# Hand-synchronised fused kernel: cross-attention and 4-bit FFN with LoRA, software-pipelined over five engines in 32 slots per block of four batches

A Trainium2 kernel in raw Bass, reviewed for correctness before it was run.

## The reference

~~~python
import numpy as np
import jax
import jax.numpy as jnp
def _softmax(x, axis=-1):
    return jax.nn.softmax(x, axis=axis)
def _gelu(x):
    return jax.nn.gelu(x, approximate=True)
def _silu(x):
    return jax.nn.silu(x)
def _sigmoid(x):
    return jax.nn.sigmoid(x)
def _layernorm(x, axis=-1, eps=1e-05):
    m = jnp.mean(x, axis=axis, keepdims=True)
    v = jnp.var(x, axis=axis, keepdims=True)
    return (x - m) / jnp.sqrt(v + eps)
def _scatter_add(tgt, idx, src, axis=0):
    return tgt.at[idx].add(src)
def _segment_sum(src, seg, n):
    return jax.ops.segment_sum(src, seg, n)
kernel_name = 'mk_xattn_ffn_d1_seqx_r4_ef840a'
def setup_inputs(seed: int=0):
    np.random.seed(seed)
    _w = jnp.asarray
    def _rec_inputs():
        import jax
        import jax.numpy as jnp
        _rk = jax.random.key(seed)
        x = 7.22e-05 + 1 * jax.random.normal(jax.random.fold_in(_rk, 1), (16, 128, 512), jnp.float32)
        _lenS = 128 - jax.random.randint(jax.random.fold_in(_rk, 7), (16,), 0, max(1, 128 // 4) + 1, jnp.int32)
        _lenS2 = 128 - jax.random.randint(jax.random.fold_in(_rk, 8), (16,), 0, max(1, 128 // 4) + 1, jnp.int32)
        _ctx_512P = jax.random.normal(jax.random.fold_in(_rk, 11), (16, 16, 128), jnp.float32)
        _ctx_512c = jax.random.dirichlet(jax.random.fold_in(_rk, 511), 0.3 * jnp.ones((16,), jnp.float32), (16, 128))
        _ctx_512t = jnp.einsum('bsk,bkd->bsd', _ctx_512c, _ctx_512P)
        _ctx_512t = _ctx_512t * jax.lax.rsqrt(jnp.mean(jnp.square(_ctx_512t)) + 1e-12) * 0.953939
        ctx_512 = -0.000514642 + 1.00011 * (_ctx_512t + 0.3 * jax.random.normal(jax.random.fold_in(_rk, 611), (16, 128, 128), jnp.float32))
        return (x, ctx_512)
    x, ctx_512 = _rec_inputs()
    def _L0_xattn_setup():
        import jax, jax.numpy as jnp
        import numpy as np
        N_HEADS = 16
        N_KV_HEADS = 4
        ROPE_THETA = 10000.0
        EPS = 1e-05
        def _rms_norm(x, w):
            var = jnp.mean(x * x, axis=-1, keepdims=True)
            return x * jax.lax.rsqrt(var + EPS) * w
        def _rope_sin_cos(T, head_dim, dtype):
            inv_freq = 1.0 / ROPE_THETA ** (jnp.arange(0, head_dim, 2, dtype=jnp.float32) / head_dim)
            t = jnp.arange(T, dtype=jnp.float32)
            freqs = jnp.outer(t, inv_freq)
            emb = jnp.concatenate([freqs, freqs], -1)
            return (jnp.sin(emb).astype(dtype)[None, None], jnp.cos(emb).astype(dtype)[None, None])
        def _rotate_half(x):
            h = x.shape[-1] // 2
            x1, x2 = (x[..., :h], x[..., h:])
            return jnp.concatenate([-x2, x1], axis=-1)
        key = jax.random.key(seed)
        ks = jax.random.split(key, 6)
        B, T, C = (2, 512, 512)
        Ckv = C // N_HEADS * N_KV_HEADS
        return {'q': jax.random.normal(ks[0], (B, T, C), jnp.float32), 'k': jax.random.normal(ks[1], (B, T, Ckv), jnp.float32), 'v': jax.random.normal(ks[2], (B, T, Ckv), jnp.float32), 'q_norm_w': jnp.ones((C,), jnp.float32), 'k_norm_w': jnp.ones((Ckv,), jnp.float32), 'w_out': jax.random.normal(ks[3], (C, C), jnp.float32) * C ** (-0.5)}
    _L0_xattn_all = _L0_xattn_setup()
    _L0_xattn_in = {k: v for k, v in _L0_xattn_all.items() if k in ('q_norm_w', 'k_norm_w', 'w_out')}
    del _L0_xattn_all
    def _L0_ffn_setup():
        import jax, jax.numpy as jnp
        import numpy as np
        BLOCK = 64
        def dequant4bit(q, scale):
            return (q.astype(jnp.float32) - 7.5) * jnp.repeat(scale, BLOCK, axis=1)
        key = jax.random.key(seed)
        ks = jax.random.split(key, 11)
        B, S, D, H, R = (4, 512, 512, 2048, 16)
        return {'x1': jax.random.normal(ks[0], (B, S, D), jnp.float32), 'w_up_q': jax.random.randint(ks[1], (H, D), 0, 16, dtype=jnp.int32), 'w_up_scale': jax.random.uniform(ks[2], (H, D // BLOCK), jnp.float32) * 0.02, 'b_up': jax.random.normal(ks[3], (H,), jnp.float32) * 0.01, 'w_up_lora_a': jax.random.normal(ks[4], (D, R), jnp.float32) * 0.02, 'w_up_lora_b': jax.random.normal(ks[5], (R, H), jnp.float32) * 0.02, 'w_down_q': jax.random.randint(ks[6], (D, H), 0, 16, dtype=jnp.int32), 'w_down_scale': jax.random.uniform(ks[7], (D, H // BLOCK), jnp.float32) * 0.02, 'b_down': jax.random.normal(ks[8], (D,), jnp.float32) * 0.01, 'w_down_lora_a': jax.random.normal(ks[9], (H, R), jnp.float32) * 0.02, 'w_down_lora_b': jax.random.normal(ks[10], (R, D), jnp.float32) * 0.02}
    _L0_ffn_all = _L0_ffn_setup()
    _L0_ffn_in = {k: v for k, v in _L0_ffn_all.items() if k in ('w_up_q', 'w_up_scale', 'b_up', 'w_up_lora_a', 'w_up_lora_b', 'w_down_q', 'w_down_scale', 'b_down', 'w_down_lora_a', 'w_down_lora_b')}
    del _L0_ffn_all
    return {'x': x, 'ctx_512': ctx_512, 'L0_xattn_q_norm_w': _L0_xattn_in['q_norm_w'], 'L0_xattn_k_norm_w': _L0_xattn_in['k_norm_w'], 'L0_xattn_w_out': _L0_xattn_in['w_out'], 'L0_ffn_w_up_q': _L0_ffn_in['w_up_q'], 'L0_ffn_w_up_scale': _L0_ffn_in['w_up_scale'], 'L0_ffn_b_up': _L0_ffn_in['b_up'], 'L0_ffn_w_up_lora_a': _L0_ffn_in['w_up_lora_a'], 'L0_ffn_w_up_lora_b': _L0_ffn_in['w_up_lora_b'], 'L0_ffn_w_down_q': _L0_ffn_in['w_down_q'], 'L0_ffn_w_down_scale': _L0_ffn_in['w_down_scale'], 'L0_ffn_b_down': _L0_ffn_in['b_down'], 'L0_ffn_w_down_lora_a': _L0_ffn_in['w_down_lora_a'], 'L0_ffn_w_down_lora_b': _L0_ffn_in['w_down_lora_b']}
def reference(x, ctx_512, L0_xattn_q_norm_w, L0_xattn_k_norm_w, L0_xattn_w_out, L0_ffn_w_up_q, L0_ffn_w_up_scale, L0_ffn_b_up, L0_ffn_w_up_lora_a, L0_ffn_w_up_lora_b, L0_ffn_w_down_q, L0_ffn_w_down_scale, L0_ffn_b_down, L0_ffn_w_down_lora_a, L0_ffn_w_down_lora_b):
    import jax
    import jax.numpy as jnp
    def _L0_xattn_ref(q, k, v, q_norm_w, k_norm_w, w_out):
        import jax, jax.numpy as jnp
        import numpy as np
        N_HEADS = 16
        N_KV_HEADS = 4
        ROPE_THETA = 10000.0
        EPS = 1e-05
        def _rms_norm(x, w):
            var = jnp.mean(x * x, axis=-1, keepdims=True)
            return x * jax.lax.rsqrt(var + EPS) * w
        def _rope_sin_cos(T, head_dim, dtype):
            inv_freq = 1.0 / ROPE_THETA ** (jnp.arange(0, head_dim, 2, dtype=jnp.float32) / head_dim)
            t = jnp.arange(T, dtype=jnp.float32)
            freqs = jnp.outer(t, inv_freq)
            emb = jnp.concatenate([freqs, freqs], -1)
            return (jnp.sin(emb).astype(dtype)[None, None], jnp.cos(emb).astype(dtype)[None, None])
        def _rotate_half(x):
            h = x.shape[-1] // 2
            x1, x2 = (x[..., :h], x[..., h:])
            return jnp.concatenate([-x2, x1], axis=-1)
        B, T, C = q.shape
        hd = C // N_HEADS
        g = N_HEADS // N_KV_HEADS
        q = _rms_norm(q, q_norm_w)
        k = _rms_norm(k, k_norm_w)
        q = q.reshape(B, T, N_HEADS, hd).transpose(0, 2, 1, 3)
        k = k.reshape(B, T, N_KV_HEADS, hd).transpose(0, 2, 1, 3)
        v = v.reshape(B, T, N_KV_HEADS, hd).transpose(0, 2, 1, 3)
        sin, cos = _rope_sin_cos(T, hd, q.dtype)
        q = q * cos + _rotate_half(q) * sin
        k = k * cos + _rotate_half(k) * sin
        qg = q.reshape(B, N_KV_HEADS, g, T, hd)
        scale = 1.0 / jnp.sqrt(jnp.asarray(hd, q.dtype))
        scores = jnp.einsum('bgnqd,bgkd->bgnqk', qg, k) * scale
        causal = jnp.tril(jnp.ones((T, T), bool))
        scores = jnp.where(causal, scores, jnp.asarray(-1e+30, scores.dtype))
        attn = jax.nn.softmax(scores, axis=-1)
        out = jnp.einsum('bgnqk,bgkd->bgnqd', attn, v)
        out = out.reshape(B, N_HEADS, T, hd).transpose(0, 2, 1, 3).reshape(B, T, C)
        return out @ w_out.T
    def _L0_ffn_ref(x1, w_up_q, w_up_scale, b_up, w_up_lora_a, w_up_lora_b, w_down_q, w_down_scale, b_down, w_down_lora_a, w_down_lora_b):
        import jax, jax.numpy as jnp
        import numpy as np
        BLOCK = 64
        def dequant4bit(q, scale):
            return (q.astype(jnp.float32) - 7.5) * jnp.repeat(scale, BLOCK, axis=1)
        w_up = dequant4bit(w_up_q, w_up_scale).T
        y1 = x1 @ w_up + b_up + x1 @ w_up_lora_a @ w_up_lora_b
        x2 = jax.nn.relu(y1)
        w_down = dequant4bit(w_down_q, w_down_scale).T
        y2 = x2 @ w_down + b_down + x2 @ w_down_lora_a @ w_down_lora_b
        return y2
    x = x + _L0_xattn_ref(_layernorm(x, axis=-1), ctx_512, ctx_512, L0_xattn_q_norm_w, L0_xattn_k_norm_w, L0_xattn_w_out)
    x = x + _L0_ffn_ref(_layernorm(x, axis=-1), L0_ffn_w_up_q, L0_ffn_w_up_scale, L0_ffn_b_up, L0_ffn_w_up_lora_a, L0_ffn_w_up_lora_b, L0_ffn_w_down_q, L0_ffn_w_down_scale, L0_ffn_b_down, L0_ffn_w_down_lora_a, L0_ffn_w_down_lora_b)
    return x
_drawn_inputs = setup_inputs
def setup_inputs(seed=0):
    import zlib
    import numpy as np
    out = dict(_drawn_inputs(seed))
    spreads = {'L0_xattn_q_norm_w': (1.0, 0.2), 'L0_xattn_k_norm_w': (1.0, 0.2)}
    factors = {'L0_ffn_b_up': 7.881, 'L0_ffn_b_down': 8.0}
    for name, (base, spread) in spreads.items():
        noise = np.random.default_rng([zlib.crc32(name.encode()), seed]).standard_normal(out[name].shape)
        drawn = base * np.exp(spread * noise) if base else spread * noise
        out[name] = jnp.asarray(drawn.astype(out[name].dtype))
    for name, factor in factors.items():
        out[name] = (out[name] * factor).astype(out[name].dtype)
    return out
~~~

## The kernel

A first version; none has passed the check yet.

The kernel runs the whole layer in raw Bass: combined layernorm and RMS norm, RoPE, grouped causal attention, output projection, second layernorm, and a dequantised FFN with its LoRA product folded into the weights. Sixteen batches go in four blocks, and attention of block i+1 shares 32 slots with the feed-forward of block i; during block 0 those slots prepare the weights instead. Precision is kept by splitting operands into high and low parts (F32R for scores and projection, F16 with power-of-two scaling for the FFN) and summing three products. Every cross-engine dependence, and every same-engine one outside PE, is carried by a counting semaphore.

~~~python
from contextlib import ExitStack
import concourse.bass as bass
import numpy as np
from concourse import mybir
F32 = mybir.dt.float32
F32R = mybir.dt.float32r
F16 = mybir.dt.float16
I32 = mybir.dt.int32
ALU = mybir.AluOpType
ACT = mybir.ActivationFunctionType
AXX = mybir.AxisListType.X
P = 128
EPS = 1e-5
XN_SCALE = 1024.0
W_TOP, X2_TOP = 2.0 ** 13, 2.0 ** 14
BIG = 1e30
BPB = 4
SLOTS = 32
BASE = (0, 6, 12, 19)
R_STATS, R_CENTRE, R_ROPE, R_TURN = 0, 1, 2, 3
R_SCORES = (4, 5)
R_PT = (7, 8)
R_PV, R_PROJ, R_NORM2 = 9, 10, 11
TURN2 = (17, 19, 26, 31)
def build(nc, x, ctx, qw, kw, wo, wuq, wus, bu, wua, wub, wdq, wds, bd, wda, wdb,
          cos_t, sin_t, causal, ident_d, out):
    B, T, C = x.shape
    CK = ctx.shape[2]
    HD, NG = 32, 4
    NN = C // HD // NG
    H = wuq.shape[0]
    R = wua.shape[1]
    KC, HC = C // P, H // P
    NBLK = B // BPB
    QB = 64
    SC = float(np.float32(1.0) / np.sqrt(np.float32(HD)))
    assert T == P and CK == P and NBLK == 4 and HC == 16 and KC == 4 and NN == 4
    with ExitStack() as es:
        def sb(name, shape, dt=F32):
            return es.enter_context(nc.sbuf_tensor(name, shape, dt))
        def sem(name):
            return es.enter_context(nc.semaphore(name))
        wu_hi, wu_lo = sb("wu_hi", [P, KC, H], F16), sb("wu_lo", [P, KC, H], F16)
        wd_hi, wd_lo = sb("wd_hi", [P, HC, C], F16), sb("wd_lo", [P, HC, C], F16)
        wo_hi, wo_lo = sb("wo_hi", [P, NN, C], F32R), sb("wo_lo", [P, NN, C], F32R)
        xnT_hi, xnT_lo = sb("xnT_hi", [P, KC, BPB * P], F16), sb("xnT_lo", [P, KC, BPB * P], F16)
        big = sb("big", [P, 8192])
        x2_hi = big[:, 0:4096].bitcast(F16).rearrange("p (h t) -> p h t", h=HC)
        x2_lo = big[:, 4096:8192].bitcast(F16).rearrange("p (h t) -> p h t", h=HC)
        stage = big[:, 0:4096].rearrange("p (b j c) -> p b j c", b=2, j=4)
        stage_i = big[:, 0:4096].bitcast(I32).rearrange("p (b j c) -> p b j c", b=2, j=4)
        b_up_lora = big[0:R, 4096:6144]
        a_dnT = big[0:R, 6144:8192]
        a_upT, b_dn_lora = sb("a_upT", [R, C]), sb("b_dn_lora", [R, C])
        relu = sb("relu", [P, 2, BPB * P])
        xt = sb("xt", [P, BPB, C])
        x1 = sb("x1", [P, BPB, C])
        y = sb("y", [P, BPB, C])
        kvt = sb("kvt", [P, BPB, CK])
        cw, sw = sb("cw", [P, C]), sb("sw", [P, C])
        cwk, swk = sb("cwk", [P, CK]), sb("swk", [P, CK])
        mask, ident = sb("mask", [P, P]), sb("ident", [P, P])
        cos_s, sin_s = sb("cos_s", [P, HD]), sb("sin_s", [P, HD])
        bd_bc = sb("bd_bc", [P, C])
        xc = sb("xc", [P, C])
        t_cos, t_sin, q = sb("t_cos", [P, C]), sb("t_sin", [P, C]), sb("q", [P, C])
        k_cos, k_sin, k_sum, k = (sb(s, [P, CK]) for s in ("k_cos", "k_sin", "k_sum", "k"))
        sq_junk = sb("sq_junk", [P, CK])
        qT_hi, qT_lo = sb("qT_hi", [P, NN, P], F32R), sb("qT_lo", [P, NN, P], F32R)
        kD_hi, kD_lo = sb("kD_hi", [P, NG, P], F32R), sb("kD_lo", [P, NG, P], F32R)
        pr = sb("pr", [P, NN, NG, P])
        prT = sb("prT", [P, NG, NN, P])
        a_nat = prT[:, 0, 0:3, :].rearrange("p a b -> p (a b)")[:, 0:(KC + HC) * R]
        oT_hi, oT_lo = sb("oT_hi", [P, NN, P], F32R), sb("oT_lo", [P, NN, P], F32R)
        xn2 = sb("xn2", [P, 2, C])
        stats, stats2 = sb("stats", [P, 2, 6]), sb("stats2", [P, 2, 6])
        spare = sb("spare", [P, 1])
        mv, mv2 = sb("mv", [P, 2, 2]), sb("mv2", [P, 2, 2])
        ssq = sb("ssq", [P, 2])
        arg, inv = sb("arg", [P, 2, 2]), sb("inv", [P, 2, 2])
        arg2, inv2 = sb("arg2", [P, 2]), sb("inv2", [P, 2])
        minus_half = sb("minus_half", [P, 2])
        nmax = sb("nmax", [P, 2, NN * NG])
        rsum, rinv = sb("rsum", [P, 2, NN * NG]), sb("rinv", [P, 2, NN * NG])
        s_up, s_dn = sb("s_up", [P, HC, C // QB]), sb("s_dn", [P, KC, H // QB])
        b_up = sb("b_up", [P, HC])
        tops, tops_all = sb("tops", [P, 8]), sb("tops_all", [P, 8])
        tmp = sb("tmp", [P, 16])
        kap = sb("kap", [P, 4])
        su, sd = sb("su", [P, 1]), sb("sd", [P, 1])
        def bank(name):
            return es.enter_context(nc.psum_tensor(name, [P, 512], F32))
        ff = [bank("ff0"), bank("ff1")]
        sbk = [bank("sb0"), bank("sb1")]
        tb = [bank("tb0"), bank("tb1")]
        pvb, prb = bank("pvb"), bank("prb")
        norm_w_in = sem("norm_w_in")
        consts_in, scales_in, wout_in = sem("consts_in"), sem("scales_in"), sem("wout_in")
        wq_in = [sem("wq_in0"), sem("wq_in1")]
        x_in = [sem(f"x_in{i}") for i in range(BPB)]
        kv_in = [sem(f"kv_in{i}") for i in range(BPB)]
        y_out = [sem(f"y_out{i}") for i in range(BPB)]
        tops_zero, tops_ready, tops_reduced = sem("tops_zero"), sem("tops_ready"), sem("tops_reduced")
        scale_steps, scales_ready = sem("scale_steps"), sem("scales_ready")
        tables_ready, pool_consts, diag_zero = sem("tables_ready"), sem("pool_consts"), sem("diag_zero")
        a_turned, a_copied = sem("a_turned"), sem("a_copied")
        wo_ordered = sem("wo_ordered")
        wo_turned, wo_high, wo_low = sem("wo_turned"), sem("wo_high"), sem("wo_low")
        deq_v, deq_g, deq_g1 = sem("deq_v"), sem("deq_g"), sem("deq_g1")
        w_turned, w_high, w_low = sem("w_turned"), sem("w_high"), sem("w_low")
        x_stats, x_moments, ctx_sq = sem("x_stats"), sem("x_moments"), sem("ctx_sq")
        norm_args, norms = sem("norm_args"), sem("norms")
        x_centred, q_cos, q_sin, q_ready = sem("x_centred"), sem("q_cos"), sem("q_sin"), sem("q_ready")
        k_parts, k_summed, k_ready = sem("k_parts"), sem("k_summed"), sem("k_ready")
        q_turned, k_turned = sem("q_turned"), sem("k_turned")
        q_high, q_low, k_high, k_low = sem("q_high"), sem("q_low"), sem("k_high"), sem("k_low")
        scores, masked, row_max = sem("scores"), sem("masked"), sem("row_max")
        exps, inv_sums, probs = sem("exps"), sem("inv_sums"), sem("probs")
        probs_turned, probsT = sem("probs_turned"), sem("probsT")
        heads_out, o_high, o_low = sem("heads_out"), sem("o_high"), sem("o_low")
        projected, x1_ready = sem("projected"), sem("x1_ready")
        x1_stats, x1_moments, arg2_ready, norm2 = sem("x1_stats"), sem("x1_moments"), sem("arg2_ready"), sem("norm2")
        xn2_ready, xn2_turned, xn_high, xn_low = sem("xn2_ready"), sem("xn2_turned"), sem("xn_high"), sem("xn_low")
        up_done, relu_done, x2_high, x2_low = sem("up_done"), sem("relu_done"), sem("x2_high"), sem("x2_low")
        down_done, down_read, y_base = sem("down_done"), sem("down_read"), sem("y_base")
        wuq_v = wuq.rearrange("(g j p) c -> g p j c", p=P, j=4)
        wdq_v = wdq.rearrange("(j p) (g c) -> g p j c", p=P, c=512)
        out_v = out
        wo_nat = y
        def after(eng, s, value):
            if not isinstance(value, int) or value > 0:
                eng.wait_ge(s, value)
        def halves(v, swap):
            v = v.rearrange("p (h s d) -> p h s d", s=2, d=HD // 2)
            return v[:, :, ::-1, :] if swap else v
        def scale_of(t):
            g, j = divmod(t, 4)
            v = s_up[:, t, :] if g < 4 else s_dn[:, j, 8 * (g - 4):8 * (g - 4) + 8]
            return v.unsqueeze(2).broadcast_to([P, 8, QB])
        block = es.enter_context(nc.Block())
        @block.sync
        def _(sp):
            def load_batch(A, c):
                after(sp, x1_ready, 4 * A - 3 + c)
                sp.dma_start(xt[:, c, :], x[4 * A + c]).then_inc(x_in[c], 16)
                after(sp, heads_out, 4 * A - 3 + c)
                sp.dma_start(kvt[:, c, :], ctx[4 * A + c]).then_inc(kv_in[c], 16)
            def load_group(g):
                if g >= 2:
                    after(sp, w_turned, 4 * (g - 1))
                src = wuq_v[g] if g < 4 else wdq_v[g - 4]
                sp.dma_start(stage_i[:, g % 2], src).then_inc(wq_in[g % 2], 16)
            load_batch(0, 0)
            load_batch(0, 1)
            load_group(0)
            sp.dma_start(pr[:].rearrange("p n g t -> p n (g t)"), wo.rearrange("(j p) c -> p j c", p=P)).then_inc(wout_in, 16)
            load_group(1)
            load_group(2)
            load_batch(0, 2)
            load_group(3)
            load_batch(0, 3)
            for g in range(4, 8):
                load_group(g)
            with sp.Fori(0, NBLK - 1) as i:
                for c in range(BPB):
                    load_batch(i + 1, c)
        @block.gpsimd
        def _(pool):
            for src, dst in ((bd, bd_bc), (qw, cw), (kw, cwk)):
                n = src.shape[0]
                pool.dma_start(dst[:], src.rearrange("(a n) -> a n", a=1).broadcast_to([P, n])).then_inc(norm_w_in, 16)
            for src, dst in ((qw, sw), (kw, swk)):
                sv = src.rearrange("(a h s d) -> a h s d", a=1, s=2, d=HD // 2)
                dv = dst[:].rearrange("p (h s d) -> p h s d", s=2, d=HD // 2)
                n = src.shape[0] // HD
                for s in range(2):
                    pool.dma_start(dv[:, :, s, :], sv[:, :, 1 - s, :].broadcast_to([P, n, HD // 2])).then_inc(norm_w_in, 16)
            pool.memset(minus_half[:], -0.5).then_inc(pool_consts, 1)
            for t in (kD_hi, kD_lo):
                pool.memset(t[:].bitcast(F32), 0.0).then_inc(diag_zero, 1)
            pool.wait_ge(norm_w_in, 16 * 7)
            pool.wait_ge(consts_in, 16 * 4)
            for dst, tab in ((cw, cos_s), (sw, sin_s), (cwk, cos_s), (swk, sin_s)):
                v = dst[:].rearrange("p (h d) -> p h d", d=HD)
                pool.tensor_tensor(v, v, tab[:].unsqueeze(1).broadcast_to([P, v.shape[1], HD]),
                                   ALU.mult).then_inc(tables_ready, 1)
            pool.wait_ge(tables_ready, 4)
            pool.wait_ge(tops_ready, 7)
            pool.partition_all_reduce(tops_all[:], tops[:], P, bass.bass_isa.ReduceOp.max).then_inc(tops_reduced, 1)
            def dequant(t):
                g, j = divmod(t, 4)
                v, vi = stage[:, g % 2, j, :], stage_i[:, g % 2, j, :]
                pool.wait_ge(wq_in[g % 2], 16 * (g // 2 + 1))
                pool.tensor_scalar(v, vi, -7.5, 1.0, ALU.add, ALU.mult).then_inc(deq_g1, 1)
                pool.wait_ge(deq_g1, t // 2 + 1)
                pool.wait_ge(scales_ready, 5)
                pool.tensor_tensor(v.rearrange("p (b c) -> p b c", c=QB), v.rearrange("p (b c) -> p b c", c=QB),
                                   scale_of(t), ALU.mult).then_inc(deq_g, 1)
            def attention(A, s):
                for c in range(BPB):
                    r = s - BASE[c]
                    n = 4 * A + c + 1
                    p = c % 2
                    if r == R_STATS:
                        pool.wait_ge(kv_in[c], 16 * A + 16)
                        kv = kvt[:, c, :]
                        after(pool, k_turned, n - 1)
                        pool.tensor_tensor(k_cos[:], kv, cwk[:], ALU.mult).then_inc(k_parts, 1)
                        pool.tensor_tensor(halves(k_sin[:], False), halves(kv, True), halves(swk[:], False),
                                           ALU.mult).then_inc(k_parts, 1)
                        pool.wait_ge(k_parts, 2 * n)
                        pool.tensor_tensor(k_sum[:], k_cos[:], k_sin[:], ALU.add).then_inc(k_summed, 1)
                        pool.wait_ge(norm_args, 2 * n)
                        pool.tensor_tensor(inv[:, p, :], arg[:, p, :], minus_half[:], ALU.pow).then_inc(norms, 1)
                        pool.wait_ge(norms, n)
                        pool.wait_ge(k_summed, n)
                        pool.tensor_tensor(k[:], k_sum[:], inv[:, p, 1:2].broadcast_to([P, CK]), ALU.mult).then_inc(k_ready, 1)
                    if r == R_CENTRE:
                        pool.wait_ge(x_centred, n)
                        pool.tensor_tensor(t_cos[:], xc[:], cw[:], ALU.mult).then_inc(q_cos, 1)
                    if r in (R_SCORES[0] + 1, R_SCORES[1] + 1):
                        for m in ((0, 1) if r == R_SCORES[0] + 1 else (2, 3)):
                            pool.wait_ge(inv_sums, 2 * (n - 1) + m // 2 + 1)
                            pool.tensor_tensor(pr[:, m], pr[:, m],
                                               rinv[:, p, 4 * m:4 * m + 4].unsqueeze(2).broadcast_to([P, NG, P]),
                                               ALU.mult).then_inc(probs, 1)
                    if r == R_PROJ:
                        pool.wait_ge(arg2_ready, n)
                        pool.tensor_tensor(inv2[:, p:p + 1], arg2[:, p:p + 1], minus_half[:, 0:1],
                                           ALU.pow).then_inc(norm2, 1)
            def residual(F, c):
                pool.wait_ge(x1_ready, 4 * F + c + 1)
                after(pool, y_out[c], 16 * F)
                if isinstance(F, int) and F == 0:
                    pool.wait_ge(wo_turned, NN)
                pool.tensor_tensor(y[:, c, :], x1[:, c, :], bd_bc[:], ALU.add).then_inc(y_base, 1)
            pool.wait_ge(wo_turned, NN)
            for s in range(SLOTS):
                if s == 0:
                    dequant(1)
                    dequant(3)
                if s + 4 < 32 and (s + 4) % 2:
                    dequant(s + 4)
                attention(0, s)
            with pool.Fori(0, NBLK - 1) as i:
                for s in range(SLOTS):
                    if s < BPB:
                        residual(i, s)
                    attention(i + 1, s)
            for c in range(BPB):
                residual(NBLK - 1, c)
        @block.scalar
        def _(act):
            for src, dst in ((ident_d, ident), (causal, mask), (cos_t, cos_s), (sin_t, sin_s)):
                act.dma_start(dst[:], src).then_inc(consts_in, 16)
            act.dma_start(s_up[:], wus.rearrange("(c p) b -> p c b", p=P)).then_inc(scales_in, 16)
            act.dma_start(s_dn[:], wds.rearrange("(c p) b -> p c b", p=P)).then_inc(scales_in, 16)
            act.dma_start(b_up[:], bu.rearrange("(c p) -> p c", p=P), allow_slow_non_contiguous=True).then_inc(scales_in, 16)
            act.dma_start(a_nat[:, 0:KC * R].rearrange("p (c r) -> p c r", r=R),
                          wua.rearrange("(c p) r -> p c r", p=P)).then_inc(scales_in, 16)
            act.dma_start(a_nat[:, KC * R:].rearrange("p (c r) -> p c r", r=R),
                          wda.rearrange("(c p) r -> p c r", p=P)).then_inc(scales_in, 16)
            act.dma_start(b_up_lora, wub).then_inc(scales_in, 16)
            act.dma_start(b_dn_lora[:], wdb).then_inc(scales_in, 16)
            act.wait_ge(wout_in, 16)
            for j in range(KC):
                act.activation(wo_nat[:, j, :].rearrange("p (n g d) -> p n g d", g=NG, d=HD),
                               pr[:, j].rearrange("p a t -> p (a t)").rearrange("p (g n d) -> p n g d", g=NG, d=HD),
                               ACT.Copy).then_inc(wo_ordered, 1)
            act.wait_ge(a_turned, 1)
            act.activation(a_upT[:], ff[0][0:R, :], ACT.Copy).then_inc(a_copied, 1)
            for i in range(4):
                act.wait_ge(a_turned, i + 2)
                act.activation(a_dnT[:, 512 * i:512 * i + 512], ff[(i + 1) % 2][0:R, :], ACT.Copy).then_inc(a_copied, 1)
            for m in range(NN):
                act.wait_ge(wo_turned, m + 1)
                act.activation(wo_hi[:, m, :], ff[(m + 1) % 2][:], ACT.Copy).then_inc(wo_high, 1)
            def weights(s):
                act.wait_ge(w_turned, s + 1)
                dst = wu_hi[:, s % 4, 512 * (s // 4):512 * (s // 4) + 512] if s < 16 else wd_hi[:, s - 16, :]
                act.activation(dst, ff[s % 2][:], ACT.Copy).then_inc(w_high, 1)
            def attention(A, s):
                for c in range(BPB):
                    r = s - BASE[c]
                    n = 4 * A + c + 1
                    p = c % 2
                    if r == R_STATS:
                        act.wait_ge(kv_in[c], 16 * A + 16)
                        act.activation(sq_junk[:], kvt[:, c, :], ACT.Square, accum_out=ssq[:, p:p + 1]).then_inc(ctx_sq, 1)
                    if r == R_TURN:
                        act.wait_ge(q_turned, n)
                        act.activation(qT_hi[:].rearrange("p n t -> p (n t)"), tb[0][:], ACT.Copy).then_inc(q_high, 1)
                        act.wait_ge(k_turned, n)
                        act.wait_ge(diag_zero, 2)
                        for g in range(NG):
                            d = slice(HD * g, HD * g + HD)
                            last = act.activation(kD_hi[d, g, :], tb[1][d, 0:P], ACT.Copy)
                        last.then_inc(k_high, 1)
                    if r in R_SCORES:
                        for m in ((0, 1) if r == R_SCORES[0] else (2, 3)):
                            act.wait_ge(row_max, 4 * (n - 1) + m + 1)
                            for g in range(NG):
                                j = 4 * m + g
                                last = act.activation(pr[:, m, g, :], pr[:, m, g, :], ACT.Exp,
                                                      bias=nmax[:, p, j:j + 1], scale=-1.0,
                                                      accum_out=rsum[:, p, j:j + 1])
                            last.then_inc(exps, 1)
                    if r in R_PT:
                        for m in ((0, 1) if r == R_PT[0] else (2, 3)):
                            act.wait_ge(probs_turned, 4 * (n - 1) + m + 1)
                            act.activation(prT[:, :, m, :], tb[m % 2][:].rearrange("p (g t) -> p g t", g=NG),
                                           ACT.Copy).then_inc(probsT, 1)
                    if r == R_PV:
                        act.wait_ge(heads_out, n)
                        act.activation(oT_hi[:].rearrange("p n t -> p (n t)"), pvb[:], ACT.Copy).then_inc(o_high, 1)
                    if s == TURN2[c]:
                        act.wait_ge(xn2_turned, n)
                        act.activation(xnT_hi[:, :, P * c:P * c + P], prb[:].rearrange("p (k t) -> p k t", k=KC),
                                       ACT.Copy, scale=XN_SCALE).then_inc(xn_high, 1)
            def hidden(F, h):
                act.wait_ge(up_done, 16 * F + h + 1)
                after(act, x2_low, 16 * F + max(h - 1, 0))
                act.activation(relu[:, h % 2, :], ff[h % 2][:], ACT.Relu, bias=b_up[:, h:h + 1],
                               scale=su[:]).then_inc(relu_done, 1)
                act.wait_ge(relu_done, 16 * F + h + 1)
                act.activation(x2_hi[:, h, :], relu[:, h % 2, :], ACT.Copy).then_inc(x2_high, 1)
            def store(F, t):
                act.wait_ge(down_read, 4 * F + 4 + t + 1)
                act.dma_start(out_v[4 * F + t], y[:, t, :]).then_inc(y_out[t], 16)
            def feed_forward(F, s):
                if 1 <= s <= 16:
                    hidden(F, s - 1)
                if s in (20, 24, 28):
                    store(F, (s - 20) // 4)
            for s in range(SLOTS):
                attention(0, s)
                weights(s)
            act.wait_ge(scales_ready, 5)
            with act.Fori(0, NBLK - 1) as i:
                for s in range(SLOTS):
                    attention(i + 1, s)
                    feed_forward(i, s)
                store(i, 3)
            for s in range(SLOTS):
                feed_forward(NBLK - 1, s)
            store(NBLK - 1, 3)
            for t in range(BPB):
                act.wait_ge(y_out[t], 16 * NBLK)
        @block.tensor
        def _(pe):
            def turn(dst, src, **kw):
                return pe.matmul(dst, src, ident[0:src.shape[0], 0:src.shape[0]], is_transpose=True, **kw)
            pe.wait_ge(consts_in, 16 * 4)
            pe.wait_ge(scales_in, 16 * 7)
            for i in range(5):
                if i >= 2:
                    pe.wait_ge(a_copied, i - 1)
                for j in range(4):
                    b = 4 * i + j
                    last = turn(ff[i % 2][0:R, P * j:P * j + P], a_nat[:, R * b:R * b + R], start=True, stop=True)
                last.then_inc(a_turned, 1)
            pe.wait_ge(wo_ordered, KC)
            for m in range(NN):
                if m < 2:
                    pe.wait_ge(a_copied, m + 4)
                else:
                    pe.wait_ge(wo_low, m - 1)
                for j in range(KC):
                    last = turn(ff[(m + 1) % 2][:, P * j:P * j + P], wo_nat[:, j, P * m:P * m + P], start=True, stop=True)
                last.then_inc(wo_turned, 1)
            def weights(s):
                if s < 2:
                    pe.wait_ge(wo_low, NN)
                elif s < 30:
                    pe.wait_ge(w_low, s - 1)
                else:
                    pe.wait_ge(down_read, s - 29)
                g, j = divmod(s, 4)
                if s == 0:
                    pe.wait_ge(scales_ready, 5)
                if s < 16:
                    a, b = a_upT[:, P * j:P * j + P], b_up_lora[:, 512 * g:512 * g + 512]
                else:
                    a, b = a_dnT[:, P * (s - 16):P * (s - 16) + P], b_dn_lora[:]
                pe.matmul(ff[s % 2][:], a, b, start=True, stop=False, skip_group_check=True)
                if j == 0:
                    pe.wait_ge(deq_v, 2 * g + 2)
                    pe.wait_ge(deq_g, 2 * g + 2)
                for t in range(4):
                    last = turn(ff[s % 2][:, P * t:P * t + P], stage[:, g % 2, t, P * j:P * j + P],
                                start=False, stop=(t == 3), skip_group_check=True)
                last.then_inc(w_turned, 1)
            def attention(A, s):
                for c in range(BPB):
                    r = s - BASE[c]
                    n = 4 * A + c + 1
                    if r == R_TURN:
                        after(pe, probsT, 4 * (n - 1))
                        pe.wait_ge(q_ready, n)
                        for m in range(NN):
                            last = turn(tb[0][:, P * m:P * m + P], q[:, P * m:P * m + P], start=True, stop=True)
                        last.then_inc(q_turned, 1)
                        pe.wait_ge(k_ready, n)
                        turn(tb[1][:, 0:P], k[:], start=True, stop=True).then_inc(k_turned, 1)
                    if r in R_SCORES:
                        for m in ((0, 1) if r == R_SCORES[0] else (2, 3)):
                            if m == 0:
                                pe.wait_ge(q_low, n)
                                pe.wait_ge(k_low, n)
                            after(pe, masked, 4 * (n - 1) + m - 1)
                            terms = ((qT_hi, kD_hi), (qT_lo, kD_hi), (qT_hi, kD_lo))
                            for i, (a, b) in enumerate(terms):
                                last = pe.matmul(sbk[m % 2][:], a[:, m, :], b[:].rearrange("p g t -> p (g t)"),
                                                 start=(i == 0), stop=(i == 2))
                            last.then_inc(scores, 1)
                    if r in R_PT:
                        for m in ((0, 1) if r == R_PT[0] else (2, 3)):
                            pe.wait_ge(probs, 4 * (n - 1) + m + 1)
                            if m == 0:
                                pe.wait_ge(q_low, n)
                            elif m == 1:
                                pe.wait_ge(k_low, n)
                            else:
                                pe.wait_ge(probsT, 4 * (n - 1) + m - 1)
                            for g in range(NG):
                                last = turn(tb[m % 2][:, P * g:P * g + P], pr[:, m, g, :], start=True, stop=True)
                            last.then_inc(probs_turned, 1)
                    if r == R_PV:
                        pe.wait_ge(probsT, 4 * n)
                        after(pe, o_low, n - 1)
                        for g in range(NG):
                            d = slice(HD * g, HD * g + HD)
                            last = pe.matmul(pvb[d, :], kvt[:, c, d], prT[:, g].rearrange("p n t -> p (n t)"),
                                             start=True, stop=True)
                        last.then_inc(heads_out, 1)
                    if r == R_PROJ:
                        pe.wait_ge(o_low, n)
                        after(pe, x1_ready, n - 1)
                        after(pe, xn_low, 4 * A + (0, 0, 2, 3)[c])
                        if isinstance(A, int) and c == 0:
                            pe.wait_ge(wo_low, NN)
                        terms = ((oT_hi, wo_hi), (oT_lo, wo_hi), (oT_hi, wo_lo))
                        for i, (a, b) in enumerate(terms):
                            for m in range(NN):
                                last = pe.matmul(prb[:], a[:, m, :], b[:, m, :],
                                                 start=(i == 0 and m == 0), stop=(i == 2 and m == NN - 1))
                        last.then_inc(projected, 1)
                    if s == TURN2[c]:
                        pe.wait_ge(xn2_ready, n)
                        pe.wait_ge(x1_ready, 4 * A + (2, 2, 3, 4)[c])
                        after(pe, xn_low, n - 1)
                        for m in range(KC):
                            last = turn(prb[:, P * m:P * m + P], xn2[:, c % 2, P * m:P * m + P], start=True, stop=True)
                        last.then_inc(xn2_turned, 1)
            def feed_forward(F, s):
                if s < HC:
                    if s == 0:
                        pe.wait_ge(xn_low, 4 * F + 4)
                    if s < 2:
                        pe.wait_ge(down_read, 4 * F + 3 + s)
                    else:
                        pe.wait_ge(relu_done, 16 * F + s - 1)
                    terms = ((wu_hi, xnT_hi), (wu_hi, xnT_lo), (wu_lo, xnT_hi))
                    for m in range(KC):
                        for i, (a, b) in enumerate(terms):
                            last = pe.matmul(ff[s % 2][:], a[:, m, P * s:P * s + P], b[:, m, :],
                                             start=(m == 0 and i == 0), stop=(m == KC - 1 and i == 2))
                    last.then_inc(up_done, 1)
                else:
                    t, part = divmod(s - HC, 4)
                    if part == 0:
                        if t < 2:
                            pe.wait_ge(relu_done, 16 * F + 15 + t)
                        else:
                            pe.wait_ge(down_read, 4 * F + 4 + t - 1)
                    terms = ((x2_hi, wd_hi), (x2_lo, wd_hi), (x2_hi, wd_lo))
                    for h in range(4 * part, 4 * part + 4):
                        if t == 0:
                            pe.wait_ge(x2_low, 16 * F + h + 1)
                        for i, (a, b) in enumerate(terms):
                            last = pe.matmul(ff[t % 2][:], a[:, h, P * t:P * t + P], b[:, h, :],
                                             start=(h == 0 and i == 0), stop=(h == HC - 1 and i == 2))
                    if part == 3:
                        last.then_inc(down_done, 1)
            for s in range(SLOTS):
                attention(0, s)
                weights(s)
            pe.wait_ge(w_low, 28)
            pe.wait_ge(down_read, 4)
            with pe.Fori(0, NBLK - 1) as i:
                for s in range(SLOTS):
                    attention(i + 1, s)
                    feed_forward(i, s)
            for s in range(SLOTS):
                feed_forward(NBLK - 1, s)
        @block.vector
        def _(dve):
            dve.memset(tops[:], 0.0).then_inc(tops_zero, 1)
            dve.wait_ge(tops_zero, 1)
            dve.wait_ge(scales_in, 16 * 7)
            for j, v in enumerate((s_up[:].rearrange("p a b -> p (a b)"), s_dn[:].rearrange("p a b -> p (a b)"),
                                   a_nat[:, 0:KC * R], a_nat[:, KC * R:], b_up_lora, b_dn_lora[:], b_up[:])):
                dve.tensor_reduce(tops[0:v.shape[0], j:j + 1], v, AXX, ALU.max,
                                  apply_absolute_value=True).then_inc(tops_ready, 1)
            dve.wait_ge(tops_reduced, 1)
            step = [0]
            def link(ins):
                step[0] += 1
                ins.then_inc(scale_steps, 1)
                dve.wait_ge(scale_steps, step[0])
            lora, deq, wtop, wpow, ytop = (tmp[:, 2 * i:2 * i + 2] for i in range(5))
            link(dve.tensor_tensor(lora, tops_all[:, 2:4], tops_all[:, 4:6], ALU.mult))
            link(dve.tensor_scalar(deq, tops_all[:, 0:2], 7.5, 1e-30, ALU.mult, ALU.add))
            link(dve.scalar_tensor_tensor(wtop, lora, float(R), deq, ALU.mult, ALU.add))
            link(dve.scalar_tensor_tensor(ytop[:, 0:1], wtop[:, 0:1], float(C), tops_all[:, 6:7], ALU.mult, ALU.add))
            link(dve.tensor_scalar(wpow.bitcast(I32), wtop.bitcast(I32), 0x7F800000, None, ALU.bitwise_and))
            link(dve.tensor_scalar(ytop[:, 1:2].bitcast(I32), ytop[:, 0:1].bitcast(I32), 0x7F800000, None, ALU.bitwise_and))
            link(dve.reciprocal(kap[:, 0:2], wpow))
            link(dve.reciprocal(kap[:, 2:3], ytop[:, 1:2]))
            link(dve.tensor_scalar(kap[:, 0:2], kap[:, 0:2], W_TOP, None, ALU.mult))
            link(dve.tensor_scalar(kap[:, 2:3], kap[:, 2:3], X2_TOP, None, ALU.mult))
            link(dve.tensor_scalar(su[:], wpow[:, 0:1], kap[:, 2:3], 1.0 / (W_TOP * XN_SCALE), ALU.mult, ALU.mult))
            link(dve.tensor_scalar(sd[:], wpow[:, 1:2], ytop[:, 1:2], 1.0 / (W_TOP * X2_TOP), ALU.mult, ALU.mult))
            for v, kx in ((s_up[:], kap[:, 0:1]), (s_dn[:], kap[:, 1:2]), (b_up_lora, kap[0:R, 0:1]),
                          (b_dn_lora[:], kap[0:R, 1:2]), (b_up[:], kap[:, 2:3])):
                dve.tensor_scalar(v, v, kx, None, ALU.mult).then_inc(scales_ready, 1)
            dve.wait_ge(scales_ready, 5)
            for m in range(NN):
                dve.wait_ge(wo_high, m + 1)
                dve.tensor_tensor(wo_lo[:, m, :], ff[(m + 1) % 2][:], wo_hi[:, m, :].bitcast(F32),
                                  ALU.subtract).then_inc(wo_low, 1)
            def dequant(t):
                g, j = divmod(t, 4)
                dve.wait_ge(wq_in[g % 2], 16 * (g // 2 + 1))
                dve.scalar_tensor_tensor(stage[:, g % 2, j, :].rearrange("p (b c) -> p b c", c=QB),
                                         stage_i[:, g % 2, j, :].rearrange("p (b c) -> p b c", c=QB), -7.5,
                                         scale_of(t), ALU.add, ALU.mult).then_inc(deq_v, 1)
            def weights(s):
                dve.wait_ge(w_high, s + 1)
                cols = slice(512 * (s // 4), 512 * (s // 4) + 512)
                hi, lo = ((wu_hi[:, s % 4, cols], wu_lo[:, s % 4, cols]) if s < 16 else
                          (wd_hi[:, s - 16, :], wd_lo[:, s - 16, :]))
                dve.tensor_tensor(lo, ff[s % 2][:], hi, ALU.subtract).then_inc(w_low if s < 28 else down_read, 1)
            def attention(A, s):
                for c in range(BPB):
                    r = s - BASE[c]
                    n = 4 * A + c + 1
                    p = c % 2
                    if r == R_STATS:
                        dve.wait_ge(x_in[c], 16 * A + 16)
                        dve.bn_stats(stats[:, p, :], xt[:, c, :]).then_inc(x_stats, 1)
                        dve.wait_ge(ctx_sq, n)
                        dve.wait_ge(x_stats, n)
                        dve.tensor_scalar(arg[:, p, 1:2], ssq[:, p:p + 1], 1.0 / CK, EPS,
                                          ALU.mult, ALU.add).then_inc(norm_args, 1)
                        dve.bn_aggr(mv[:, p, :], stats[:, p, :]).then_inc(x_moments, 1)
                        dve.wait_ge(x_moments, n)
                        dve.tensor_scalar(arg[:, p, 0:1], mv[:, p, 1:2], 1.0 + EPS, EPS * EPS,
                                          ALU.mult, ALU.add).then_inc(norm_args, 1)
                    if r == R_CENTRE:
                        dve.wait_ge(norms, n)
                        after(dve, q_cos, n - 1)
                        dve.tensor_scalar(xc[:], xt[:, c, :], mv[:, p, 0:1], inv[:, p, 0:1],
                                          ALU.subtract, ALU.mult).then_inc(x_centred, 1)
                        dve.wait_ge(x_centred, n)
                        dve.tensor_tensor(halves(t_sin[:], False), halves(xc[:], True), halves(sw[:], False),
                                          ALU.mult).then_inc(q_sin, 1)
                    if r == R_ROPE:
                        dve.wait_ge(q_cos, n)
                        dve.wait_ge(q_sin, n)
                        after(dve, q_turned, n - 1)
                        dve.tensor_tensor(q[:].rearrange("p (n g d) -> p g n d", g=NG, d=HD),
                                          t_cos[:].rearrange("p (g n d) -> p g n d", g=NG, d=HD),
                                          t_sin[:].rearrange("p (g n d) -> p g n d", g=NG, d=HD),
                                          ALU.add).then_inc(q_ready, 1)
                    if r == R_TURN:
                        dve.wait_ge(q_high, n)
                        dve.tensor_tensor(qT_lo[:].rearrange("p n t -> p (n t)"), tb[0][:],
                                          qT_hi[:].rearrange("p n t -> p (n t)").bitcast(F32),
                                          ALU.subtract).then_inc(q_low, 1)
                        dve.wait_ge(k_high, n)
                        dve.wait_ge(diag_zero, 2)
                        for g in range(NG):
                            d = slice(HD * g, HD * g + HD)
                            last = dve.tensor_tensor(kD_lo[d, g, :], tb[1][d, 0:P], kD_hi[d, g, :].bitcast(F32),
                                                     ALU.subtract)
                        last.then_inc(k_low, 1)
                    if r in R_SCORES:
                        ms = (0, 1) if r == R_SCORES[0] else (2, 3)
                        for m in ms:
                            dve.wait_ge(scores, 4 * (n - 1) + m + 1)
                            dve.scalar_tensor_tensor(pr[:, m], sbk[m % 2][:].rearrange("p (g t) -> p g t", g=NG), -SC,
                                                     mask[:].unsqueeze(1).broadcast_to([P, NG, P]),
                                                     ALU.mult, ALU.add).then_inc(masked, 1)
                        for m in ms:
                            dve.wait_ge(masked, 4 * (n - 1) + m + 1)
                            dve.tensor_reduce(nmax[:, p, 4 * m:4 * m + 4], pr[:, m], AXX, ALU.min).then_inc(row_max, 1)
                    if r in (R_SCORES[0] + 1, R_SCORES[1] + 1):
                        m = 0 if r == R_SCORES[0] + 1 else 2
                        dve.wait_ge(exps, 4 * (n - 1) + m + 2)
                        dve.reciprocal(rinv[:, p, 4 * m:4 * m + 8], rsum[:, p, 4 * m:4 * m + 8]).then_inc(inv_sums, 1)
                    if r == R_PV:
                        dve.wait_ge(o_high, n)
                        dve.tensor_tensor(oT_lo[:].rearrange("p n t -> p (n t)"), pvb[:],
                                          oT_hi[:].rearrange("p n t -> p (n t)").bitcast(F32),
                                          ALU.subtract).then_inc(o_low, 1)
                    if r == R_PROJ:
                        dve.wait_ge(projected, n)
                        after(dve, y_base, n - 4)
                        dve.tensor_tensor(x1[:, c, :], prb[:], xt[:, c, :], ALU.add).then_inc(x1_ready, 1)
                        dve.wait_ge(x1_ready, n)
                        dve.bn_stats(stats2[:, p, :], x1[:, c, :]).then_inc(x1_stats, 1)
                        dve.wait_ge(x1_stats, n)
                        dve.memset(spare[:], 0.0)
                        dve.bn_aggr(mv2[:, p, :], stats2[:, p, :]).then_inc(x1_moments, 1)
                        dve.wait_ge(x1_moments, n)
                        dve.tensor_scalar(arg2[:, p:p + 1], mv2[:, p, 1:2], EPS, None, ALU.add).then_inc(arg2_ready, 1)
                    if r == R_NORM2:
                        dve.wait_ge(norm2, n)
                        after(dve, xn2_turned, n - 2)
                        dve.tensor_scalar(xn2[:, p, :], x1[:, c, :], mv2[:, p, 0:1], inv2[:, p:p + 1],
                                          ALU.subtract, ALU.mult).then_inc(xn2_ready, 1)
                    if s == TURN2[c]:
                        dve.wait_ge(xn_high, n)
                        dve.scalar_tensor_tensor(xnT_lo[:, :, P * c:P * c + P], prb[:].rearrange("p (k t) -> p k t", k=KC),
                                                 XN_SCALE, xnT_hi[:, :, P * c:P * c + P],
                                                 ALU.mult, ALU.subtract).then_inc(xn_low, 1)
            def result(F, t):
                dve.wait_ge(down_done, 4 * F + t + 1)
                dve.wait_ge(y_base, 4 * F + t + 1)
                dve.scalar_tensor_tensor(y[:, t, :], ff[t % 2][:], sd[:], y[:, t, :],
                                         ALU.mult, ALU.add).then_inc(down_read, 1)
            def feed_forward(F, s):
                if 1 <= s <= 16:
                    h = s - 1
                    dve.wait_ge(x2_high, 16 * F + h + 1)
                    dve.tensor_tensor(x2_lo[:, h, :], relu[:, h % 2, :], x2_hi[:, h, :], ALU.subtract).then_inc(x2_low, 1)
                if s in (20, 24, 28):
                    result(F, (s - 20) // 4)
            for s in range(SLOTS):
                if s == 0:
                    dequant(0)
                    dequant(2)
                if s + 4 < 32 and (s + 4) % 2 == 0:
                    dequant(s + 4)
                attention(0, s)
                weights(s)
            with dve.Fori(0, NBLK - 1) as i:
                for s in range(SLOTS):
                    attention(i + 1, s)
                    feed_forward(i, s)
                result(i, 3)
            for s in range(SLOTS):
                feed_forward(NBLK - 1, s)
            result(NBLK - 1, 3)
_INS = ["x", "ctx_512", "L0_xattn_q_norm_w", "L0_xattn_k_norm_w", "L0_xattn_w_out",
        "L0_ffn_w_up_q", "L0_ffn_w_up_scale", "L0_ffn_b_up", "L0_ffn_w_up_lora_a", "L0_ffn_w_up_lora_b",
        "L0_ffn_w_down_q", "L0_ffn_w_down_scale", "L0_ffn_b_down", "L0_ffn_w_down_lora_a", "L0_ffn_w_down_lora_b"]
def shape_tables(T=128, HD=32, theta=10000.0):
    f = np.float32
    inv_freq = f(1.0) / np.power(f(theta), np.arange(0, HD, 2, dtype=f) / f(HD)).astype(f)
    freqs = np.outer(np.arange(T, dtype=f), inv_freq).astype(f)
    emb = np.concatenate([freqs, freqs], -1)
    sin = np.sin(emb).astype(f)
    sin[:, :HD // 2] *= f(-1.0)
    causal = np.where(np.tril(np.ones((T, T), bool)), f(0), f(BIG)).astype(f)
    return {"cos_t": np.cos(emb).astype(f), "sin_t": sin, "causal": causal, "ident": np.eye(T, dtype=f)}
def kernel(**inputs):
    import concourse.bacc as _bacc
    from concourse import mybir as _mybir
    from concourse.bass_utils import run_bass_kernel_spmd as _run
    nc = _bacc.Bacc("TRN2", target_bir_lowering=False, num_devices=1)
    arrays, args = {}, []
    for name, a in [(n, inputs[n]) for n in _INS] + list(shape_tables().items()):
        a = np.ascontiguousarray(a)
        arrays[f"in_{name}"] = a
        args.append(nc.dram_tensor(f"in_{name}", a.shape, _mybir.dt.from_np(a.dtype), kind="ExternalInput").ap())
    args.append(nc.dram_tensor("out_0", tuple(inputs["x"].shape), _mybir.dt.float32, kind="ExternalOutput").ap())
    build(nc, *args)
    r = _run(nc, [arrays], core_ids=[0])
    return r.results[0]["out_0"]
~~~

## The check

The check is the build for the chip, then a run in the instruction-level simulator with its race detector on. The run must end, and the outputs must be finite and agree with the reference within bounds. The ways it can end:

A. it passes
B. a data race: two accesses to the same memory (SBUF, PSUM or DRAM) that nothing orders, a PSUM bank conflict among them
C. a semaphore race: a wait that different increments can meet, or an increment or clear that is not ordered with a wait and can change what the wait sees
D. deadlock or hang: instructions wait on each other for ever, whether the build finds the cycle, the simulator stops, or the run times out
E. NaN or inf turns up in an output or on the way
F. wrong values: finite, but they differ from the reference by more than the check allows
G. a read of memory that was never written or still holds another tile's data, or an access out of bounds
H. the build refuses the kernel: no space, an operand or instruction that the hardware rules do not allow, or a check of the builder such as low-precision accumulation
I. the chip stops the program with an error

## The review, before the run

**`ff` banks.** During weight preparation PE waits `w_low, s - 1`, so step s-2 on the same bank has been read by ACT and then by DVE. DVE's steps 28..31 increment `down_read` instead. PE steps 30 and 31 wait for `down_read` 1 and 2, which match. In the FFN, slot 0 waits `4 * F + 3`: weights(30) for F=0, result t=2 of the previous block afterwards. Slot 1 waits for one more. The down pass waits `relu_done` 16F+15+t for t<2 and `4 * F + 4 + t - 1` later. All correct.

**`prb`, shared by projection and second transpose.** PE order by slot is P0(10), P1(16), T0(17), T1(19), P2(22), T2(26), P3(29), T3(31). The tables `(0, 0, 2, 3)` on `xn_low` and `(2, 2, 3, 4)` on `x1_ready`, with the waits for `n - 1` beside them, cover each predecessor's reader. ACT reads before DVE through `xn_high`.

**`tb`, `sbk`, `pvb`.** R_TURN waits `probsT` 4(n-1). R_PT then waits `q_low`, `k_low` and `probsT` for m = 0, 1, and 2 or 3. `masked >= 4(n-1)+m-1` is exactly the last reader of `sbk[m % 2]`, across batches too. `pvb` waits `o_low` n-1.

**Single-buffered SBUF.** `xc` waits `q_cos`, and DVE has already waited on its own `q_sin`. `q` waits `q_turned`. `k_cos` and `k` wait `k_turned`. `pr`, `prT`, `qT`, `kD` and `oT` are protected by PE order, because the semaphore their writer waits on comes after PE's last read. Buffers indexed `c % 2` are reused two batches later, after waits that cover them.

**Aliases.** `wo_nat = y` is released by Pool's `wo_turned, NN`. `a_nat` in `prT` is read by PE and DVE long before the first `probsT`. `x2_hi` over `stage`, and `x2_lo` over `b_up_lora` and `a_dnT`, are first written after `up_done`, behind every weight matmul. `relu` waits for `x2_low` of h-2.

**`xt`, `kvt`, `x1`, `y`.** Reloads wait for `x1_ready` and `heads_out` of the same c one block earlier. `x1` waits `y_base, n - 4`. `y` waits `y_out[c], 16 * F`.

**Same-engine reads.** DVE chains wait (`x_stats`, `x_moments`, `masked`, `x1_stats`, `link`). `minus_half` has no direct wait, as `pool_consts` is never used, but Pool's wait on `tables_ready` 4 follows it. The `spare` memset writes a location nobody reads.

**Deadlock.** Group g loads after `w_turned` 4(g-1), reached at slot 4g-5, and its first dequantisation is at slot 4g-4. Within a slot the dependences run ACT, DVE, Pool for statistics and PE, ACT, DVE for evacuation; no cycle was found. Trips 0..2 plus the epilogue give four blocks, and the final wait is 64 per `y_out`.

**DMA semaphores.** `norm_w_in` waits for 7×16, `consts_in` 4×16, `scales_in` 7×16: each the full total. `wq_in`, `x_in` and `kv_in` never have two transfers in flight.

**Maths.** var(1+eps)+eps² is the exact merged norm. The (g n d) to (n g d) reorder agrees between `q`, the block-diagonal `kD`, `pvb` and `wo`. Scaled weights stay below 2^14, normalised x below 23200, and the hidden activation below 2^15, all inside F16. `su` and `sd` undo the scales.

**Space.** About 211.5 kB per partition, near 211.8 kB with 32-byte padding, against about 212,800 B. It fits narrowly. All eight PSUM banks are used.

**Least trust.** In `weights`, the LoRA matmul opens the bank and fp32 transposes then add with `start=False`. The Trainium skill's PSUM page says that transposes of 1- and 2-byte elements never accumulate; it implies that a 4-byte one does, and these are fp32. If the simulator overwrote instead, about 3% of the weight magnitude would be lost. Next come `kD`, zeroed through `bitcast(F32)` and read as F32R, and Pool's `ALU.pow`. These are builder questions that the code alone cannot close.

Chances: A 0.62, B 0.08, C 0.03, D 0.04, E 0.01, F 0.07, G 0.02, H 0.12, I 0.01.

Forecast: A

## The result

The version passed the check.

## Why

The version built, ended, showed no race and agreed with the reference. No earlier try and no run with a part left out is shown. What follows is therefore a reading of the code against one pass, and every slip named below is not run.

**`prb`, shared by two users.** By slot, PE uses it for projections 0 and 1 (10, 16), transposes 0 and 1 (17, 19), projection 2 (22), transpose 2 (26), projection 3 (29) and transpose 3 (31). `after(pe, xn_low, 4 * A + (0, 0, 2, 3)[c])` makes projection 2 wait for both transposes to be read. `(2, 2, 3, 4)` on `x1_ready` does the converse. With 1 in place of the first 2 of that second table, transpose 0 could overwrite the bank while DVE still forms `x1` for c = 1. The same change in the `xn_low` table would not open a race: projection 2 also waits for `o_low`, which DVE raises for c = 2 in slot 21, behind its `xnT_lo` of c = 1 in slot 19.

**`ff` banks and a counter with two phases.** DVE's weight steps 28 to 31 increment `down_read`, through `w_low if s < 28 else down_read`. PE steps 30 and 31 wait for 1 and 2. Every later wait counts those four steps, as in `down_read, 4 * F + 4 + t + 1`. Without them, `store(0, 0)` would wait for 1, already met, and could send `y` out before the result.

**`xnT`, one buffer across blocks.** The up pass reads it in slots 0 to 15. The next block first rewrites it at `TURN2` = 17. ACT writes after `xn2_turned`, which PE raises behind the last up matmul in its own order. With a first entry of 15, the transpose would come before up matmul 15, because `attention` precedes `feed_forward` in a slot. With nothing else changed PE would then hang, since that transpose waits for `x1_ready` 4A + 2 and projection 1 comes at slot 16. With that wait lowered to 4A + 1, ACT could overwrite `xnT_hi` before up matmul 15 reads it.

**Aliases.** `wo_nat = y` is free once Pool passes `pool.wait_ge(wo_turned, NN)` before its slots. The test `isinstance(F, int) and F == 0` inside `residual` never holds, since the calls pass the loop value or 3, so the outer wait does the work. `x2_hi` and `x2_lo` overlay `stage`, `b_up_lora` and `a_dnT`. Their first writes depend on `up_done`, behind all weight matmuls in PE order.

**Reloads.** `xt` waits for `x1_ready, 4 * A - 3 + c`, which is 4(A-1)+c+1, the same c one block earlier. `kvt` waits for the same count of `heads_out`.

**Range.** `tops` is zeroed before the reductions, so the rows that the R-partition tensors leave out are defined. Power-of-two scaling keeps weights below 2^14 and hidden values below 2^15. Normalised x is at most about 22.6, or 23,150 after `XN_SCALE`. F16 holds all three.

**Space.** The tensors add to 211,484 B per partition before padding, against about 212,800 B. One more `[P, C]` fp32 tile of 2,048 B would not fit.

**What the pass does not settle.** The LoRA matmul opens the bank with `stop=False`, and four fp32 transposes follow with `start=False`. If they overwrote, the LoRA part would vanish, about 3% of the weight size. The bounds of the check are not shown, so the pass suggests accumulation but does not prove it. It also does not separate waits and instructions that are needed from those that are redundant, such as `dve.memset(spare[:], 0.0)` after a wait that already orders the read.

## On a chip

The least certain point for a chip is whether the fp32 transposes add onto the LoRA product. The page "PSUM — Partial Sum Buffer" of the Trainium skill says that 1- and 2-byte transposes never accumulate and that an fp32 one set the written bit, but lists no trn2 measurement of fp32 transposes adding onto a matmul. No chip run is shown, so timing and arithmetic there are also open.

## The review in hindsight

The forecast of A was right. Much of its support was the slot-by-slot listing for `prb`, with both wait tables checked against it, together with the `ff` count across the change of phase. Those are two of the places where a bank or a counter serves more than one user (`tb` is another), and both were worked with numbers.

The space estimate, "About 211.5 kB", agrees with a fresh sum of 211,484 B. The 0.12 on a builder refusal did not come true: the space, the `bitcast(F32)` zeroing of `kD` and Pool's `ALU.pow` were all accepted.

One real gap: `xnT_hi` and `xnT_lo` are never named. They are single buffers, read by one block's up pass and rewritten by the next block's attention. The slot numbers (up pass ends at 15, `TURN2` starts at 17) protect them, through PE order before `xn2_turned` and through ACT's wait on `up_done` in `hidden` at slot 16, so they belonged in the list.

The doubt over `start=False` transposes was well placed, and the pass alone does not fully answer it.

## What to carry to other kernels

When one PSUM bank or one counter serves two phases, list its uses in the order the issuing engine reaches them and check each wait number against the last reader, including the first and last trip. For a single buffer reused across pipelined blocks, find the slot of the last read and of the first rewrite, and the order within a slot. Before mixing transposes and matmuls in one accumulation, check the element size, because the PSUM page of the Trainium skill says that 1- and 2-byte transposes overwrite.
